# A change to a kernel

A Trainium2 kernel in Tile. Each change is traced through the code before it is run; then its result is given, and at the end why.

## The inputs

From the reference program:

~~~python
kernel_name = 'mk_conv_preact_d4_conv_nchw32_c1f305'
~~~

The reference program's inputs, by name, type and shape:

~~~text
x: float32 [8, 32, 256, 256]
L0_conv_w1r: float32 [32, 32, 32, 32]
L0_conv_w1i: float32 [32, 32, 32, 32]
L0_conv_w2r: float32 [32, 32, 32, 32]
L0_conv_w2i: float32 [32, 32, 32, 32]
L0_conv_bias: float32 [1, 32, 1, 1]
L1_conv_kernel: float32 [5, 5]
L2_conv_weight_ih: float32 [96, 96]
L2_conv_bias_ih: float32 [96]
L2_conv_weight_hh: float32 [96, 32]
L2_conv_bias_hh: float32 [96]
L3_conv_W: float32 [32, 160, 1, 1]
L3_conv_b: float32 [32]
~~~

## The kernel

This version passes the check below. Parts that the changes do not touch are left out, as marked.

~~~python
from contextlib import ExitStack
import numpy as np
import concourse.bass as bass
import concourse.tile as tile
from concourse import mybir
from concourse._compat import with_exitstack
F32 = mybir.dt.float32
AF = mybir.ActivationFunctionType
ALU = mybir.AluOpType
AX = mybir.AxisListType
PSUM = bass.MemoryType.PSUM
DRAM = bass.MemoryType.DRAM
P = 128
B, C, H, W = 8, 32, 256, 256
NG = 16
KM = 32
# ... lines 17 to 22 stand in the diff
    nc = tc.nc
    k = Consts()
    for name in ("fh", "fw", "gw", "eh", "ident", "ident32", "shift", "pair"):
        t = pool.tile(list(d[name].shape), F32, name=f"c_{name}")
        nc.sync.dma_start(out=t, in_=d[name])
        setattr(k, name, t)
    k.mean = pool.tile([P, P], F32, name="c_mean")
    nc.vector.memset(k.mean, 1.0 / P)
    k.mhalf = pool.tile([P, NG], F32, name="c_mhalf")
    nc.vector.memset(k.mhalf, -0.5)
    return k
def finish_stats(tc, pool, psum, k, mv, n, lhsT, tag, ptag="stat", pbufs=1):
    nc = tc.nc
    sq = pool.tile([P, n], F32, name=f"sq_{tag}", tag=f"sq_{tag}")
    nc.vector.tensor_tensor(sq, mv[:, :, 0], mv[:, :, 0], ALU.mult)
    nc.vector.tensor_tensor(mv[:, :, 1], mv[:, :, 1], sq, ALU.add)
    ps = psum.tile([P, n, 2], F32, name=f"stat_{tag}", tag=ptag, bufs=pbufs)
    nc.tensor.matmul(ps, lhsT=lhsT, rhs=mv, start=True, stop=True)
    st = pool.tile([P, n, 2], F32, name=f"st_{tag}", tag=f"st_{tag}")
    nc.vector.tensor_copy(st, ps)
    sq2 = pool.tile([P, n], F32, name=f"sq2_{tag}", tag=f"sq2_{tag}")
    nc.vector.tensor_tensor(sq2, st[:, :, 0], st[:, :, 0], ALU.mult)
    ve = pool.tile([P, n], F32, name=f"ve_{tag}", tag=f"ve_{tag}")
    nc.vector.tensor_tensor(ve, st[:, :, 1], sq2, ALU.subtract)
    nc.vector.tensor_scalar(ve, ve, 0.0, EPS, ALU.max, ALU.add)
    nc.gpsimd.tensor_tensor(st[:, :, 1], ve, k.mhalf[:, :n], ALU.pow)
    return st, ve
def forward_dft(tc, k, d, xfd):
    nc = tc.nc
    x = d["x"]
    CH = 8
    with ExitStack() as ctx:
        xp = ctx.enter_context(tc.tile_pool(name="a1x", bufs=4))
        wk = ctx.enter_context(tc.tile_pool(name="a1w", bufs=2))
        sm = ctx.enter_context(tc.tile_pool(name="a1s", bufs=3))
        ps = ctx.enter_context(tc.tile_pool(name="a1p", bufs=2, space=PSUM))
        ng = CH // 2
        units = [(b, c0) for b in range(B) for c0 in range(0, C, CH)]
        held = {}
        def prepare(u):
            b, c0 = units[u]
            xt = xp.tile([P, 2, CH, W], F32, name=f"xa_{u}", tag="xa")
            for ht in range(2):
                nc.sync.dma_start(
                    out=xt[:, ht],
                    in_=x[b, c0 : c0 + CH, ht * P : (ht + 1) * P, :].rearrange("c p w -> p c w"),
                )
            bs = sm.tile([P, ng, 2, 6], F32, name=f"bs_{u}", tag="bs")
            mv = sm.tile([P, ng, 2], F32, name=f"mv_{u}", tag="mv")
            for g in range(ng):
                for ht in range(2):
                    nc.vector.bn_stats(bs[:, g, ht, :], xt[:, ht, 2 * g : 2 * g + 2, :])
                nc.vector.bn_aggr(mv[:, g, :], bs[:, g])
            st, _ = finish_stats(tc, sm, ps, k, mv, ng, k.mean, "a1")
            for g in range(ng):
                nc.vector.tensor_scalar(
                    xt[:, :, 2 * g : 2 * g + 2, :],
                    xt[:, :, 2 * g : 2 * g + 2, :],
                    st[:, g, 0:1],
                    st[:, g, 1:2],
                    ALU.subtract,
                    ALU.mult,
                )
            held[u] = xt
        def transform(u, s2):
            c0, xt = units[u][1], held.pop(u)
            y = wk.tile([P, 2, 2, CH, KH], F32, name=f"y_{u}", tag="y")
            for q in range(2):
                for wt in range(2):
                    yp = ps.tile([P, 4, 2 * KH], F32, name=f"yp_{u}_{q}_{wt}", tag="yp", bufs=4)
                    for i in range(4):
                        for ht in range(2):
                            nc.tensor.matmul(
                                yp[:, i, :],
                                lhsT=xt[:, ht, 4 * q + i, wt * P : (wt + 1) * P],
                                rhs=k.fh[:, ht, :],
                                start=(ht == 0),
                                stop=(ht == 1),
                            )
                    nc.scalar.copy(
                        y[:, wt, :, 4 * q : 4 * q + 4, :],
                        yp.rearrange("p i (s k) -> p s i k", s=2),
                    )
            sp = ps.tile([P, CH, KH], F32, name=f"sp_{u}", tag="sp")
            for wt in range(2):
                for cs in range(2):
                    nc.tensor.matmul(
                        sp,
                        lhsT=k.fw[:, wt, cs, :],
                        rhs=y[:, wt, cs],
                        start=(wt == 0 and cs == 0),
                        stop=(wt == 1 and cs == 1),
# ... lines 115 to 117 left out
        for u, (b, c0) in enumerate(units):
            if u + 1 < len(units):
                prepare(u + 1)
            if c0 == 0:
                s2 = wk.tile([P, C, KH], F32, name=f"s2_{b}", tag="s2")
            transform(u, s2)
            if c0 + CH == C:
# ... lines 125 to 131 left out
def mix_modes(tc, d, xfd, smd):
    nc = tc.nc
    KC = 4
    HY = KM // 2
    with ExitStack() as ctx:
        wp = ctx.enter_context(tc.tile_pool(name="mw", bufs=3))
        one = ctx.enter_context(tc.tile_pool(name="m1", bufs=1))
        ps = ctx.enter_context(tc.tile_pool(name="mp", bufs=4, space=PSUM))
        xf = one.tile([P, 2, B, KM, KH], F32, name="xf")
        for s in range(2):
            for ri in range(2):
                p0 = 64 * s + 32 * ri
                for ro in range(2):
                    nc.sync.dma_start(out=xf[p0 : p0 + 32, ro], in_=xfd[s, ri ^ ro])
            p0 = 64 * s + 32
            nc.vector.tensor_scalar_mul(xf[p0 : p0 + 32, 0], xf[p0 : p0 + 32, 0], -1.0)
        sm = one.tile([P, 2 * B, HY, KM], F32, name="sm")
        ws = ((d["w1r"], d["w1i"]), (d["w2r"], d["w2i"]))
        n = 0
        for k0 in range(0, KM, KC):
            wt = wp.tile([P, C, KC * KM], F32, name=f"wt_{k0}", tag="wt")
            for s in range(2):
                for ri in range(2):
                    p0 = 64 * s + 32 * ri
                    nc.sync.dma_start(
                        out=wt[p0 : p0 + 32],
                        in_=ws[s][ri][:, :, k0 : k0 + KC, :].rearrange("i o x y -> i o (x y)"),
                    )
            for kp in range(0, KC, 2):
                for s in range(2):
                    r0 = 64 * s
                    mp = ps.tile([P, 2 * B, HY, 2], F32, name=f"mp_{k0}_{kp}_{s}", tag="mp")
                    for yh in range(2):
                        c0 = r0 + 32 * yh
                        for yl in range(HY):
                            ky = yh * HY + yl
                            for j in range(2):
                                kx = k0 + kp + j
                                nc.tensor.matmul(
                                    mp[c0 : c0 + 32, :, yl, j],
                                    lhsT=wt[r0 : r0 + 64, :, (kp + j) * KM + ky],
                                    rhs=xf[r0 : r0 + 64, :, :, ky, kx if s == 0 else KM - kx],
# ... lines 174 to 176 left out
                    dst = sm[r0 : r0 + 64, :, :, k0 + kp : k0 + kp + 2]
                    if n % 2:
                        nc.scalar.copy(dst, mp[r0 : r0 + 64])
                    else:
                        nc.vector.tensor_copy(dst, mp[r0 : r0 + 64])
                    n += 1
        for s in range(2):
            for yh in range(2):
                p0 = 64 * s + 32 * yh
                for ro in range(2):
                    nc.sync.dma_start(
                        out=smd[ro, yh, :, :, :, s, :].rearrange("b y o x -> o (b y) x"),
                        in_=sm[p0 : p0 + 32, ro * B : (ro + 1) * B].rearrange("o b y x -> o (b y) x"),
                    )
def inverse_and_conv(tc, k, d, smd, x2d, stb):
    nc = tc.nc
    x = d["x"]
    CH = 8
    HP = H + 4
    NX = 3
    with ExitStack() as ctx:
        one = ctx.enter_context(tc.tile_pool(name="a2c", bufs=1))
        xp = ctx.enter_context(tc.tile_pool(name="a2x", bufs=3))
        wk = ctx.enter_context(tc.tile_pool(name="a2w", bufs=3))
        sm = ctx.enter_context(tc.tile_pool(name="a2s", bufs=4))
        ps = ctx.enter_context(tc.tile_pool(name="a2p", bufs=2, space=PSUM))
        bias = one.tile([P, C], F32, name="bias0")
        nc.sync.dma_start(out=bias, in_=d["b0"].partition_broadcast(P))
        kb = one.tile([P, 25], F32, name="kb")
        nc.sync.dma_start(out=kb, in_=d["k1"].partition_broadcast(P))
        band = one.tile([P, 5, 192], F32, name="band")
        for dh in range(5):
            for j in range(5):
                kk = kb[:, 5 * dh + j : 5 * dh + j + 1]
                src = k.shift[:, j : j + 192]
                if j == 0:
                    nc.vector.tensor_scalar_mul(band[:, dh, :], src, kk)
                else:
                    nc.vector.scalar_tensor_tensor(band[:, dh, :], src, kk, band[:, dh, :], ALU.mult, ALU.add)
        xns = []
        for i in range(NX):
            t = one.tile([P, 2, 2, HP], F32, name=f"xn_{i}")
            nc.vector.memset(t, 0.0)
            xns.append(t)
        units = [(b, g) for b in range(B) for g in range(NG)]
        chunks, spectra, x1s = {}, {}, {}
        def load(b, c0):
            t = xp.tile([P, 2, CH, W], F32, name=f"xb_{b}_{c0}", tag="xb")
# ... lines 225 to 230 left out
            if c0 == 0:
                t = xp.tile([64, C, 2 * KM], F32, name=f"spec_{b}", tag="spec", bufs=2)
# ... lines 233 to 235 left out
                    )
                spectra[b] = t
        def first(u):
            b, g = units[u]
            c0 = 2 * g // CH * CH
            if (b, c0) not in chunks:
                load(b, c0)
            xt, spec = chunks[b, c0], spectra[b]
            tp = ps.tile([P, 2, W], F32, name=f"tp_{u}", tag="tp")
            for i in range(2):
                for r in range(2):
                    nc.tensor.matmul(
                        tp[64 * r : 64 * r + 64, i, :],
                        lhsT=spec[:, 2 * g + i, :],
                        rhs=k.gw[:, r, :],
                        start=True,
                        stop=True,
                    )
            tt = wk.tile([P, 2, W], F32, name=f"tt_{u}", tag="tt", bufs=2)
            nc.scalar.copy(tt, tp)
            x1 = wk.tile([P, 2, 2, H], F32, name=f"x1_{u}", tag="x1")
            bs = sm.tile([P, 2, 6], F32, name=f"bs1_{u}", tag="bs1")
            for wt in range(2):
                up = ps.tile([P, 2, H], F32, name=f"up_{u}_{wt}", tag="up")
                for i in range(2):
                    nc.tensor.matmul(
                        up[:, i, :], lhsT=tt[:, i, wt * P : (wt + 1) * P], rhs=k.eh, start=True, stop=False
                    )
                    for ht in range(2):
                        nc.tensor.matmul(
                            up[:, i, ht * P : (ht + 1) * P],
                            lhsT=xt[:, ht, (2 * g + i) % CH, wt * P : (wt + 1) * P],
                            rhs=k.ident,
                            start=False,
                            stop=(ht == 1),
                        )
                for i in range(2):
                    nc.scalar.activation(
                        x1[:, wt, i, :], up[:, i, :], AF.Identity, bias=bias[:, 2 * g + i : 2 * g + i + 1]
                    )
                nc.vector.bn_stats(bs[:, wt, :], x1[:, wt])
            mv = sm.tile([P, 1, 2], F32, name=f"mv1_{u}", tag="mv1")
            nc.vector.bn_aggr(mv[:, 0, :], bs)
            st, _ = finish_stats(tc, sm, ps, k, mv, 1, k.mean, "a2")
            nc.vector.tensor_scalar(
                xns[u % NX][:, :, :, 2 : 2 + H], x1, st[:, 0, 0:1], st[:, 0, 1:2], ALU.subtract, ALU.mult
            )
            x1s[u] = x1
        def second(u):
            b, g = units[u]
            xn, x1 = xns[u % NX], x1s.pop(u)
            vp = [ps.tile([P, 2, H], F32, name=f"vp_{u}_{wt}", tag="vp", bufs=3) for wt in range(2)]
            def own(wt, dh):
                nc.tensor.matmul(
                    vp[wt],
                    lhsT=band[:, dh, 32:160],
                    rhs=xn[:, wt, :, dh : dh + H],
                    start=(dh == 0),
                    stop=(dh == 4),
                )
            for wt in range(2):
                for dh in range(4):
                    own(wt, dh)
            for dh in range(5):
                nc.tensor.matmul(
                    vp[0][96:128],
                    lhsT=band[0:32, dh, 0:32],
                    rhs=xn[0:32, 1, :, dh : dh + H],
                    start=False,
                    stop=False,
                )
                nc.tensor.matmul(
                    vp[1][0:32],
                    lhsT=band[96:128, dh, 160:192],
                    rhs=xn[96:128, 0, :, dh : dh + H],
                    start=False,
                    stop=False,
                )
            for wt in range(2):
                own(wt, 4)
# ... lines 316 to 338 stand in the diff
        for u in range(n):
            if u + 1 < n:
                first(u + 1)
            stats[u] = second(u)
            if u >= 1:
                third(u - 1, stats.pop(u - 1))
        third(n - 1, stats.pop(n - 1))
def recurrence(tc, k, d, x2d, x3d, ckd, stb, mv3):
    nc = tc.nc
# ... lines 348 to 481 stand in the diff
        op = ctx.enter_context(tc.tile_pool(name="co", bufs=3))
        ps = ctx.enter_context(tc.tile_pool(name="cp", bufs=2, space=PSUM))
        w3 = one.tile([P, 5, C], F32, name="w3")
        b3 = one.tile([P, 1], F32, name="b3")
        for j in range(4):
# ... lines 487 to 504 stand in the diff
        for i in range(4):
            q = slice(32 * i, 32 * i + 32)
            nc.vector.tensor_copy(sel[q, :, i], shift[q])
        bp = ps.tile([P, 2, 4], F32, name="bp", tag="o0")
        nc.tensor.matmul(
            bp.rearrange("p b i -> p (b i)"),
            lhsT=wsum.rearrange("p j o -> p (j o)"),
            rhs=sel.rearrange("p b i -> p (b i)"),
            start=True,
            stop=True,
# ... lines 515 to 540 stand in the diff
        for bi in range(NB - 1, -1, -1):
            if bi > 0:
# ... lines 543 to 585 stand in the diff
                ot = op.tile([P, 4, 2 * H], F32, name=f"ot_{bi}_{b2}", tag="ot")
                for i in range(4):
                    nc.scalar.activation(ot[:, i], pts[i], AF.Identity, bias=bres[:, b2, i : i + 1])
                nc.scalar.dma_start(out=out[bi, b2], in_=ot)
@with_exitstack
def kernel_body(ctx: ExitStack, tc: tile.TileContext, d: dict, out: bass.AP):
# ... lines 592 to 604 stand in the diff
    recurrence(tc, k, d, x2d, x3d, ckd, stb, mv3)
    maxima_and_mix(tc, k, d, x3d, ckd, mv3, out)
def constants():
    n = np.arange(256)
    kh = np.arange(KH)
    ky = np.arange(KM)
    def angle(f, t):
        return 2.0 * np.pi * (np.outer(f, t) % 256) / 256.0
    a = angle(n, kh)
    fh = np.concatenate([np.cos(a), np.sin(a)], 1).reshape(2, P, 2 * KH).transpose(1, 0, 2)
    b = angle(n, ky)
    co, si = np.cos(b), np.sin(b)
    fw = np.stack([np.concatenate([co, -si, co, -si], 1), np.concatenate([-si, -co, si, co], 1)], 1)
    fw = fw.reshape(2, P, 2, P).transpose(1, 0, 2, 3)
    c = np.where(ky == 0, 1.0, 2.0)[:, None] / (H * W)
    co, si = np.cos(b).T * c, np.sin(b).T * c
    gw = np.concatenate([np.stack([co, si], 1), np.stack([-si, co], 1)], 0)
    f = np.concatenate([np.arange(KM), np.arange(-KM, 0)])
    e = angle(f, n)
    eh = np.concatenate([np.cos(e), -np.sin(e)], 0)
# ... lines 625 to 632 stand in the diff
    a = {name: np.asarray(v) for name, v in inputs.items()}
    laid = {
        "x": a["x"],
        "w1r": a["L0_conv_w1r"],
        "w1i": a["L0_conv_w1i"],
        "w2r": a["L0_conv_w2r"],
        "w2i": a["L0_conv_w2i"],
        "b0": a["L0_conv_bias"].reshape(C),
        "k1": a["L1_conv_kernel"].reshape(25),
        "wihT": a["L2_conv_weight_ih"].T,
        "bih": np.tile(a["L2_conv_bias_ih"].reshape(3, C).T, (4, 1)),
        "whhT": a["L2_conv_weight_hh"].T,
        "bhh": np.tile(a["L2_conv_bias_hh"].reshape(3, C).T, (4, 1)),
        "w3T": a["L3_conv_W"].reshape(C, 5 * C).T,
        "b3": a["L3_conv_b"],
    }
    return {name: np.ascontiguousarray(v) for name, v in laid.items()} | constants()
def kernel(**inputs):
    import concourse.bacc as _bacc
    from concourse.bass_utils import run_bass_kernel_spmd as _run
    nc = _bacc.Bacc("TRN2", target_bir_lowering=False, num_devices=1)
    arrays, d = {}, {}
    for name, a in arrays_of(inputs).items():
        arrays[f"in_{name}_dram"] = a
        d[name] = nc.dram_tensor(
            f"in_{name}_dram", a.shape, mybir.dt.from_np(a.dtype), kind="ExternalInput"
        ).ap()
    out = nc.dram_tensor("out_0_dram", (W // 8, 2, P, 4, 2 * H), F32, kind="ExternalOutput").ap()
# ... lines 661 to 665 stand in the diff
~~~

## The check

Each version is built for the chip and then run in the instruction-level simulator with its race detector on. The run must end, and the outputs must be finite and agree with the reference within bounds. A version can fail by a data race, a semaphore race, a deadlock, NaN or inf, wrong values, a read of memory that it has not written, or a refusal by the build. The simulator fills memory that was never written with NaN and refuses most reads of bytes that still belong to an earlier tile. Tile gives a tile its slot at its first write; tiles of one tag take their slots in the order in which the code first writes them, while other ready work may be reordered; a deadlock over slots is found when the kernel is built.

## Change 1, to the kernel above

~~~diff
--- before.py
+++ after.py
@@ -17,6 +17,9 @@
 KH = KM + 1
 EPS = 1e-5
 BIG = 3.0e38
+BEHIND = mybir.DependencyInfo(mybir.DependencyClass.NoSync, mybir.DependencyReason.DATA)
+A = 4
+Q = H // A
 class Consts:
     pass
 def load_consts(tc, pool, d):
@@ -316,23 +319,31 @@
             x2 = wk.tile([P, 2, 2, H], F32, name=f"x2_{u}", tag="x2")
             bs = sm.tile([P, 2, 6], F32, name=f"bs2_{u}", tag="bs2")
             for wt in range(2):
-                nc.vector.tensor_tensor(x2[:, wt], vp[wt], x1[:, wt], ALU.add)
+                for i in range(2):
+                    nc.vector.tensor_tensor(
+                        x2[:, wt, i].rearrange("p (a q) -> p a q", a=A),
+                        vp[wt][:, i].rearrange("p (q a) -> p a q", a=A),
+                        x1[:, wt, i].rearrange("p (q a) -> p a q", a=A),
+                        ALU.add,
+                    )
                 nc.vector.bn_stats(bs[:, wt, :], x2[:, wt])
             for wt in range(2):
-                nc.gpsimd.dma_start(
-                    out=x2d[b, 2 * g : 2 * g + 2, wt * P : (wt + 1) * P, :].rearrange("c p h -> p c h"),
-                    in_=x2[:, wt],
-                )
+                for i in range(2):
+                    nc.sync.dma_start(
+                        out=x2d[b, :, 2 * g + i, wt * P : (wt + 1) * P, :].rearrange("a p q -> p a q"),
+                        in_=x2[:, wt, i].rearrange("p (a q) -> p a q", a=A),
+                    )
             return bs
         def third(u, bs):
             b, g = units[u]
             mv = sm.tile([P, 1, 2], F32, name=f"mv2_{u}", tag="mv2")
             nc.vector.bn_aggr(mv[:, 0, :], bs)
             st, _ = finish_stats(tc, sm, ps, k, mv, 1, k.mean, "a3")
-            col = (b % 4) * C + 2 * g
-            nc.vector.tensor_copy(
-                stb[:, b // 4, :, col : col + 2], st[:, 0, :].unsqueeze(2).to_broadcast([P, 2, 2])
-            )
+            for kind in range(2):
+                nc.vector.tensor_copy(
+                    stb[:, kind, b, :, 2 * g : 2 * g + 2],
+                    st[:, 0, kind : kind + 1].unsqueeze(2).to_broadcast([P, A, 2]),
+                )
         n = len(units)
         stats = {}
         first(0)
@@ -348,134 +359,186 @@
     WB = 8
     NB = W // WB
     NH = 4
+    NC = 2
+    BC = B // NC
     with ExitStack() as ctx:
         one = ctx.enter_context(tc.tile_pool(name="bc", bufs=1))
-        blk = ctx.enter_context(tc.tile_pool(name="bb", bufs=3))
+        blk = ctx.enter_context(tc.tile_pool(name="bb", bufs=2))
         wk = ctx.enter_context(tc.tile_pool(name="bw", bufs=2))
-        ps = ctx.enter_context(tc.tile_pool(name="bp", bufs=2, space=PSUM))
-        wih = one.tile([P, 3, 3, P], F32, name="wih")
-        whh = one.tile([P, 3, P], F32, name="whh")
-        nc.vector.memset(wih, 0.0)
-        nc.vector.memset(whh, 0.0)
-        for j in range(4):
-            q = slice(32 * j, 32 * j + 32)
-            for t in range(3):
-                nc.sync.dma_start(
-                    out=wih[q, t, :, q],
-                    in_=d["wihT"][32 * t : 32 * t + 32, :].rearrange("c (g o) -> c g o", g=3),
-                )
-            nc.sync.dma_start(out=whh[q, :, q], in_=d["whhT"].rearrange("c (g o) -> c g o", g=3))
+        ps = ctx.enter_context(tc.tile_pool(name="bp", bufs=1, space=PSUM))
+        def rows(i):
+            return slice(32 * i, 32 * i + 32)
+        wih = one.tile([P, 3, 3, C], F32, name="wih")
+        whh = one.tile([P, 3, C], F32, name="whh")
+        wmain = one.tile([P, 3, P], F32, name="wmain")
+        nc.vector.memset(wmain, 0.0)
+        for i in range(A):
+            nc.sync.dma_start(out=wih[rows(i)], in_=d["wihT"].rearrange("(t c) (g o) -> c t g o", t=3, g=3))
+            nc.sync.dma_start(out=whh[rows(i)], in_=d["whhT"].rearrange("c (g o) -> c g o", g=3))
+            for j in range(A):
+                if abs(i - j) < 2 and (i, j) not in ((1, 2), (2, 1)):
+                    t = i - j + 1
+                    nc.sync.dma_start(
+                        out=wmain[rows(i), :, rows(j)],
+                        in_=d["wihT"][32 * t : 32 * t + 32].rearrange("c (g o) -> c g o", g=3),
+                    )
         bih = one.tile([P, 3], F32, name="bih")
         bhh = one.tile([P, 3], F32, name="bhh")
         nc.sync.dma_start(out=bih, in_=d["bih"])
         nc.sync.dma_start(out=bhh, in_=d["bhh"])
         brz = one.tile([P, 2], F32, name="brz")
         nc.vector.tensor_tensor(brz, bih[:, 0:2], bhh[:, 0:2], ALU.add)
-        sc = one.tile([P, 2, 2], F32, name="sc2")
-        scp = ps.tile([P, 2, 2], F32, name="scp", tag="r")
-        for b2 in range(2):
-            for kind in range(2):
+        scp = ps.tile([P, 2, B], F32, name="scp", tag="r0")
+        for kind in range(2):
+            for b in range(B):
                 nc.tensor.matmul(
-                    scp[:, b2, kind : kind + 1],
-                    lhsT=stb[:, b2, kind, :],
+                    scp[:, kind, b : b + 1],
+                    lhsT=stb[:, kind, b].rearrange("p a c -> p (a c)"),
                     rhs=k.ident[:, 0:1],
                     start=True,
                     stop=True,
                 )
+        sc = one.tile([P, 2, B], F32, name="sc2")
         nc.vector.tensor_copy(sc, scp)
-        shift = one.tile([P, 2], F32, name="shift2")
-        nc.vector.scalar_tensor_tensor(shift, sc[:, :, 0], -1.0, sc[:, :, 1], ALU.mult, ALU.mult)
-        hs = [[one.tile([P, H + 2], F32, name=f"hs_{b2}_{i}") for i in range(NH)] for b2 in range(2)]
+        shift = one.tile([P, B], F32, name="shift2")
+        nc.vector.scalar_tensor_tensor(shift, sc[:, 0], -1.0, sc[:, 1], ALU.mult, ALU.mult)
+        hs = [[one.tile([P, BC, Q + 2], F32, name=f"hs_{x}_{i}") for i in range(NH)] for x in range(NC)]
         for t in hs[0] + hs[1]:
             nc.vector.memset(t, 0.0)
-        bst = one.tile([P, 2, W // 2, 6], F32, name="bst")
-        blocks = {}
+        bst = one.tile([P, B, NB, 6], F32, name="bst")
+        raws, norms, psums = {}, {}, {}
         def load(bi):
-            got = []
-            for b2 in range(2):
-                t = blk.tile([P, WB, H], F32, name=f"xw_{bi}_{b2}", tag=f"xw{b2}")
-                nc.sync.dma_start(
-                    out=t,
-                    in_=x2d[4 * b2 : 4 * b2 + 4, :, bi * WB : (bi + 1) * WB, :].rearrange(
-                        "b c w h -> (b c) w h"
-                    ),
-                )
-                xn = blk.tile([P, WB, H], F32, name=f"xc_{bi}_{b2}", tag=f"xc{b2}", bufs=2)
-                nc.scalar.activation(
-                    xn, t, AF.Identity, bias=shift[:, b2 : b2 + 1], scale=sc[:, b2, 1:2]
-                )
-                got.append((t, xn))
-            blocks[bi] = got
-        def step(bi, wi, b2):
-            w = bi * WB + wi
-            raw, xn = blocks[bi][b2]
-            cur = xn[:, wi, :]
-            new = hs[b2][w % NH][:, 1 : 1 + H]
+            t = blk.tile([P, B, WB, Q], F32, name=f"xw_{bi}", tag="xw", bufs=4)
+            nc.sync.dma_start(
+                out=t.rearrange("p b w q -> p b (w q)"),
+                in_=x2d[:, :, :, bi * WB : (bi + 1) * WB, :].rearrange("b a c w q -> (a c) b (w q)"),
+            )
+            raws[bi] = t
+            norms[bi] = blk.tile([P, B, WB, Q], F32, name=f"xn_{bi}", tag="xn")
+        def normalise(bi, b):
+            nc.scalar.activation(
+                norms[bi][:, b], raws[bi][:, b], AF.Identity, bias=shift[:, b : b + 1], scale=sc[:, 1, b : b + 1]
+            )
+        def mm(out, i, j, lhsT, rhs, start, stop):
+            return nc.tensor.matmul(out[rows(j)], lhsT=lhsT, rhs=rhs[rows(i)], start=start, stop=stop)
+        R, Z, N = 0, 1, 2
+        GATES = ((R, "r"), (Z, "z"), (N, "ni"))
+        CROSS = ((0, 3, 0, 0), (2, 2, 1, 1), (0, 1, 2, 1), (2, 0, 3, 2))
+        def own(n, gate):
+            w, x = divmod(n, NC)
+            if w >= W:
+                return
+            key = ("r", "z", "nh")[gate]
+            out = psums[n, key] = ps.tile([P, BC, Q], F32, name=f"{key}_{n}", tag=f"{key}{x}")
+            cur = norms[w // WB][:, x * BC : (x + 1) * BC, w % WB, :]
+            for i in range(A):
+                mm(out, i, i, whh[rows(i), gate, :], cur, True, gate == N)
+        sem = tc.alloc_semaphore("own_parts")
+        dones = {}
+        def done(n):
+            dones[n] = tc.keep_in_program_order(nc.tensor.drain().then_inc(sem, 1))
+        def main(n, prev):
+            for gate, key in GATES:
+                if gate == N:
+                    psums[n, key] = ps.tile([P, BC, Q], F32, name=f"ni_{n}", tag=f"ni{n % NC}")
+                nc.tensor.matmul(
+                    psums[n, key], lhsT=wmain[:, gate, :], rhs=prev[:, :, 1 : 1 + Q], start=gate == N, stop=False
+                )
+        def cross(n, prev):
+            for gate, key in GATES:
+                for t, i, j, q0 in CROSS:
+                    ins = mm(psums[n, key], i, j, wih[rows(i), t, gate, :], prev[:, :, q0 : q0 + Q], False, True)
+                    if (gate, i) == (R, 3):
+                        ins._wait_ge(sem, n - NC + 1)
+                        tc.add_manual_dep(ins.ins, dones.pop(n).ins.name, BEHIND, reason="row groups of a bank")
+                own(n + 1, gate)
+            done(n + 1)
+        def step(w, x):
+            bi, wi = w // WB, w % WB
+            bs = slice(x * BC, (x + 1) * BC)
+            raw, cur = raws[bi][:, bs, wi, :], norms[bi][:, bs, wi, :]
+            new = hs[x][w % NH][:, :, 1 : 1 + Q]
             if w == 0:
                 nc.vector.tensor_copy(new, cur)
             else:
-                prev = hs[b2][(w - 1) % NH]
-                rp = ps.tile([P, H], F32, name=f"r_{w}_{b2}", tag="r")
-                zp = ps.tile([P, H], F32, name=f"z_{w}_{b2}", tag="z")
-                ni = ps.tile([P, H], F32, name=f"ni_{w}_{b2}", tag="ni")
-                nh = ps.tile([P, H], F32, name=f"nh_{w}_{b2}", tag="nh")
-                nc.tensor.matmul(rp, lhsT=whh[:, 0, :], rhs=cur, start=True, stop=False)
-                nc.tensor.matmul(zp, lhsT=whh[:, 1, :], rhs=cur, start=True, stop=False)
-                nc.tensor.matmul(nh, lhsT=whh[:, 2, :], rhs=cur, start=True, stop=True)
-                for gate, out in ((0, rp), (2, ni), (1, zp)):
-                    for t in range(3):
-                        nc.tensor.matmul(
-                            out,
-                            lhsT=wih[:, t, gate, :],
-                            rhs=prev[:, t : t + H],
-                            start=(gate == 2 and t == 0),
-                            stop=(t == 2),
-                        )
-                r = wk.tile([P, H], F32, name=f"rs_{w}_{b2}", tag=f"rs{b2}")
-                z = wk.tile([P, H], F32, name=f"zs_{w}_{b2}", tag=f"zs{b2}")
-                n = wk.tile([P, H], F32, name=f"n_{w}_{b2}", tag=f"n{b2}")
-                nc.scalar.activation(r, rp, AF.Sigmoid, bias=brz[:, 0:1])
-                nc.vector.scalar_tensor_tensor(n, nh, bhh[:, 2:3], r, ALU.add, ALU.mult)
-                nc.vector.tensor_tensor(n, ni, n, ALU.add)
+                n, prev = NC * w + x, hs[x][(w - 1) % NH]
+                if n == NC:
+                    for gate in (R, Z, N):
+                        own(n, gate)
+                    done(n)
+                main(n, prev)
+                cross(n, prev)
+                p = {g: psums.pop((NC * w + x, g)) for g in ("r", "z", "ni", "nh")}
+                r = wk.tile([P, BC, Q], F32, name=f"rs_{w}_{x}", tag=f"rs{x}")
+                z = wk.tile([P, BC, Q], F32, name=f"zs_{w}_{x}", tag=f"zs{x}")
+                n = wk.tile([P, BC, Q], F32, name=f"n_{w}_{x}", tag=f"n{x}")
+                a = wk.tile([P, BC, Q], F32, name=f"a_{w}_{x}", tag=f"a{x}")
+                nc.scalar.activation(r, p["r"], AF.Sigmoid, bias=brz[:, 0:1])
+                nc.vector.scalar_tensor_tensor(n, p["nh"], bhh[:, 2:3], r, ALU.add, ALU.mult)
+                nc.vector.tensor_tensor(n, p["ni"], n, ALU.add)
+                nc.scalar.activation(z, p["z"], AF.Sigmoid, bias=brz[:, 1:2])
                 nc.scalar.activation(n, n, AF.Tanh, bias=bih[:, 2:3])
-                nc.scalar.activation(z, zp, AF.Sigmoid, bias=brz[:, 1:2])
-                nc.vector.tensor_tensor(n, n, cur, ALU.subtract)
+                nc.vector.scalar_tensor_tensor(a, z, 1.0, cur, ALU.subtract, ALU.mult)
+                late()
                 nc.vector.tensor_tensor(n, n, z, ALU.mult)
-                nc.vector.tensor_tensor(new, n, cur, ALU.add)
-            nc.gpsimd.tensor_tensor(raw[:, wi, :], raw[:, wi, :], new, ALU.add)
-        carry = [None, None]
+                nc.vector.tensor_tensor(new, n, a, ALU.subtract)
+            nc.gpsimd.tensor_tensor(raw, raw, new, ALU.add)
+        pieces = []
+        def late():
+            if pieces:
+                pieces.pop(0)()
+        carry = [None]
+        def finish(bi):
+            raw = raws.pop(bi)
+            nc.sync.dma_start(
+                out=x3d[:, :, :, bi * WB : (bi + 1) * WB, :].rearrange("b a c w q -> (a c) b (w q)"),
+                in_=raw.rearrange("p b w q -> p b (w q)"),
+            )
+            for b in range(B):
+                pieces.append(
+                    lambda b=b: nc.vector.bn_stats(bst[:, b, bi, :], raw[:, b].rearrange("p w q -> p (w q)"))
+                )
+            if bi + 1 == NB:
+                return
+            m4 = wk.tile([P, B, 4, Q], F32, name=f"m4_{bi}", tag="m4", bufs=1)
+            m2 = wk.tile([P, B, 2, Q], F32, name=f"m2_{bi}", tag="m2", bufs=1)
+            cm = wk.tile([P, B, Q], F32, name=f"cm_{bi}", tag="cm", bufs=3)
+            for i in range(4):
+                s = slice(2 * i, 2 * i + 2)
+                pieces.append(
+                    lambda s=s: nc.vector.tensor_tensor(m4[:, s], raw[:, s, 0:4], raw[:, s, 4:8], ALU.max)
+                )
+            for i in range(2):
+                s = slice(4 * i, 4 * i + 4)
+                pieces.append(lambda s=s: nc.vector.tensor_tensor(m2[:, s], m4[:, s, 0:2], m4[:, s, 2:4], ALU.max))
+            pieces.append(lambda: nc.vector.tensor_tensor(cm, m2[:, :, 0], m2[:, :, 1], ALU.max))
+            def end():
+                if carry[0] is not None:
+                    nc.vector.tensor_tensor(cm, cm, carry[0], ALU.max)
+                carry[0] = cm
+                nc.sync.dma_start(out=ckd[bi + 1].rearrange("b a c q -> (a c) b q"), in_=cm)
+            pieces.append(end)
         load(0)
+        for b in range(B):
+            normalise(0, b)
         for bi in range(NB):
             if bi + 1 < NB:
                 load(bi + 1)
             for wi in range(WB):
-                for b2 in range(2):
-                    step(bi, wi, b2)
-            for b2 in range(2):
-                raw = blocks[bi][b2][0]
-                nc.sync.dma_start(
-                    out=x3d[4 * b2 : 4 * b2 + 4, :, bi * WB : (bi + 1) * WB, :].rearrange(
-                        "b c w h -> (b c) w h"
-                    ),
-                    in_=raw,
-                )
-                for j in range(WB // 2):
-                    nc.vector.bn_stats(bst[:, b2, bi * (WB // 2) + j, :], raw[:, 2 * j : 2 * j + 2, :])
-                if bi + 1 < NB:
-                    cm = wk.tile([P, H], F32, name=f"cm_{bi}_{b2}", tag=f"cm{b2}", bufs=3)
-                    nc.vector.tensor_reduce(cm, raw.rearrange("p w h -> p h w"), AX.X, ALU.max)
-                    if carry[b2] is not None:
-                        nc.vector.tensor_tensor(cm, cm, carry[b2], ALU.max)
-                    carry[b2] = cm
-                    nc.sync.dma_start(out=ckd[b2, bi + 1], in_=cm)
-            del blocks[bi]
-        for b2 in range(2):
-            nc.vector.bn_aggr(mv3[:, b2, :], bst[:, b2])
+                for x in range(NC):
+                    step(bi * WB + wi, x)
+                if bi + 1 < NB and wi < WB // 2:
+                    for b in (2 * wi, 2 * wi + 1):
+                        normalise(bi + 1, b)
+            finish(bi)
+        while pieces:
+            late()
+        for b in range(B):
+            nc.vector.bn_aggr(mv3[:, b, :], bst[:, b])
 def maxima_and_mix(tc, k, d, x3d, ckd, mv3, out):
     nc = tc.nc
     WB = 8
     NB = W // WB
-    NJ = 4
     with ExitStack() as ctx:
         one = ctx.enter_context(tc.tile_pool(name="cc", bufs=1))
         blk = ctx.enter_context(tc.tile_pool(name="cb", bufs=2))
@@ -487,18 +550,22 @@
             q = slice(32 * j, 32 * j + 32)
             nc.sync.dma_start(out=w3[q], in_=d["w3T"].rearrange("(t c) o -> c t o", t=5))
             nc.sync.dma_start(out=b3[q], in_=d["b3"].unsqueeze(1))
-        st, _ = finish_stats(tc, one, ps, k, mv3, 2, k.pair, "c", "o1", 2)
+        sta, _ = finish_stats(tc, one, ps, k, mv3, B, k.pair, "c", "o1", 2)
+        st = one.tile([P, 2, 2], F32, name="st3")
+        for i in range(4):
+            q = slice(32 * i, 32 * i + 32)
+            nc.vector.tensor_copy(st[q], sta[q, i::4, :])
         shift = one.tile([P, 2], F32, name="shift3")
         nc.vector.scalar_tensor_tensor(shift, st[:, :, 0], -1.0, st[:, :, 1], ALU.mult, ALU.mult)
         wsc = one.tile([P, 2, 5, C], F32, name="wsc")
         for b2 in range(2):
             nc.vector.tensor_scalar_mul(wsc[:, b2], w3, st[:, b2, 1:2])
             nc.vector.tensor_tensor(wsc[:, b2, 0], wsc[:, b2, 0], k.ident32, ALU.add)
-        wsum = one.tile([P, NJ, C], F32, name="wsum")
+        wsum = one.tile([P, A, C], F32, name="wsum")
         nc.vector.tensor_tensor(wsum[:, 0], w3[:, 0], w3[:, 1], ALU.add)
         for t in range(2, 5):
             nc.vector.tensor_tensor(wsum[:, 0], wsum[:, 0], w3[:, t], ALU.add)
-        for j in range(1, NJ):
+        for j in range(1, A):
             nc.vector.tensor_copy(wsum[:, j], wsum[:, 0])
         sel = one.tile([P, 2, 4], F32, name="sel")
         nc.vector.memset(sel, 0.0)
@@ -515,26 +582,33 @@
         )
         bres = one.tile([P, 2, 4], F32, name="bres")
         nc.vector.tensor_scalar_add(bres, bp, b3[:, 0:1])
-        cut = one.tile([P, 2, H], F32, name="cut")
-        nc.vector.memset(cut, BIG)
-        nc.vector.memset(cut[:, 0, 0:1], -BIG)
-        nc.vector.memset(cut[:, 1, H - 1 : H], -BIG)
-        cuts = one.tile([P, 2, WB, H], F32, name="cuts")
-        nc.vector.tensor_copy(cuts, cut.unsqueeze(2).to_broadcast([P, 2, WB, H]))
-        cutf = cuts.rearrange("p s w h -> p s (w h)")
+        QP = Q + 2
+        cuts = one.tile([P, 2, 2 * WB, QP], F32, name="cuts")
+        nc.vector.memset(cuts, BIG)
+        nc.vector.memset(cuts[:, 0, :, 0:1], -BIG)
+        nc.vector.memset(cuts[:, 1, :, QP - 1 : QP], -BIG)
+        cutf = cuts.rearrange("p s w q -> p s (w q)")
+        tops = [one.tile([P, 2, WB, QP], F32, name=f"top_{i}") for i in range(2)]
+        for t in tops:
+            nc.vector.memset(t, -BIG)
         xs, cks = {}, {}
         def load(bi):
-            xt = blk.tile([P, 2, WB, H], F32, name=f"x3_{bi}", tag="x3", bufs=3)
+            xt = blk.tile([P, 2, A, WB, Q], F32, name=f"x3_{bi}", tag="x3", bufs=2)
             w0 = bi * WB
             for b2 in range(2):
-                nc.sync.dma_start(
-                    out=xt[:, b2],
-                    in_=x3d[4 * b2 : 4 * b2 + 4, :, w0 : w0 + WB, :].rearrange("b c w h -> (b c) w h"),
-                )
+                for i in range(4):
+                    nc.sync.dma_start(
+                        out=xt[32 * i : 32 * i + 32, b2].rearrange("p a w q -> p a (w q)"),
+                        in_=x3d[4 * b2 + i, :, :, w0 : w0 + WB, :].rearrange("a c w q -> c a (w q)"),
+                    )
             xs[bi] = xt
             if bi > 0:
-                ck = blk.tile([P, 2, H], F32, name=f"ck_{bi}", tag="ck", bufs=3)
-                nc.sync.dma_start(out=ck, in_=ckd[:, bi].rearrange("b p h -> p b h"))
+                ck = blk.tile([P, 2, A, Q], F32, name=f"ck_{bi}", tag="ck", bufs=3)
+                for b2 in range(2):
+                    for i in range(4):
+                        nc.sync.dma_start(
+                            out=ck[32 * i : 32 * i + 32, b2], in_=ckd[bi, 4 * b2 + i].rearrange("a c q -> c a q")
+                        )
                 cks[bi] = ck
         after = None
         load(NB - 1)
@@ -543,43 +617,55 @@
                 load(bi - 1)
             xt = xs.pop(bi)
             ck = cks.pop(bi, None)
-            fwd = blk.tile([P, 2, WB, H], F32, name=f"fw_{bi}", tag="fw")
-            rev = blk.tile([P, 2, WB, H], F32, name=f"rv_{bi}", tag="rv")
+            fwd = blk.tile([P, 2, A, WB, Q], F32, name=f"fw_{bi}", tag="fw")
+            rev = blk.tile([P, 2, A, WB, Q], F32, name=f"rv_{bi}", tag="rv")
             if ck is not None:
-                nc.vector.tensor_tensor(fwd[:, :, 0, :], ck, xt[:, :, 0, :], ALU.max)
+                nc.vector.tensor_tensor(fwd[:, :, :, 0, :], ck, xt[:, :, :, 0, :], ALU.max)
             else:
-                nc.vector.tensor_copy(fwd[:, :, 0, :], xt[:, :, 0, :])
+                nc.vector.tensor_copy(fwd[:, :, :, 0, :], xt[:, :, :, 0, :])
             for w in range(1, WB):
-                nc.vector.tensor_tensor(fwd[:, :, w, :], fwd[:, :, w - 1, :], xt[:, :, w, :], ALU.max)
+                nc.vector.tensor_tensor(fwd[:, :, :, w, :], fwd[:, :, :, w - 1, :], xt[:, :, :, w, :], ALU.max)
             if after is not None:
-                nc.vector.tensor_tensor(rev[:, :, WB - 1, :], after, xt[:, :, WB - 1, :], ALU.max)
+                nc.vector.tensor_tensor(rev[:, :, :, WB - 1, :], after, xt[:, :, :, WB - 1, :], ALU.max)
             else:
-                nc.vector.tensor_copy(rev[:, :, WB - 1, :], xt[:, :, WB - 1, :])
+                nc.vector.tensor_copy(rev[:, :, :, WB - 1, :], xt[:, :, :, WB - 1, :])
             for w in range(WB - 2, -1, -1):
-                nc.vector.tensor_tensor(rev[:, :, w, :], rev[:, :, w + 1, :], xt[:, :, w, :], ALU.max)
-            after = rev[:, :, 0, :]
-            downs, ups = [], []
-            for b2 in range(2):
-                xf = xt[:, b2].rearrange("p w h -> p (w h)")
-                down = blk.tile([P, WB * H], F32, name=f"dn_{bi}_{b2}", tag="dn", bufs=2)
-                up = blk.tile([P, WB * H], F32, name=f"up_{bi}_{b2}", tag="up", bufs=2)
-                nc.vector.tensor_tensor_scan(down, cutf[:, 0, :], xf, -BIG, ALU.min, ALU.max)
-                nc.vector.tensor_tensor_scan(
-                    up[:, ::-1], cutf[:, 1, ::-1], xf[:, ::-1], -BIG, ALU.min, ALU.max
-                )
-                downs.append(down.rearrange("p (w h) -> p w h", w=WB))
-                ups.append(up.rearrange("p (w h) -> p w h", w=WB))
+                nc.vector.tensor_tensor(rev[:, :, :, w, :], rev[:, :, :, w + 1, :], xt[:, :, :, w, :], ALU.max)
+            after = rev[:, :, :, 0, :]
+            x = [xt[:, :, a] for a in range(A)]
+            down = blk.tile([P, 3, 2, WB, Q], F32, name=f"dn_{bi}", tag="dn", bufs=1)
+            up = blk.tile([P, 3, 2, WB, Q], F32, name=f"up_{bi}", tag="up", bufs=1)
+            top = tops[bi % 2]
+            dq = blk.tile([P, 2, WB, QP], F32, name=f"dq_{bi}", tag="dq", bufs=1)
+            uq = blk.tile([P, 2, WB, QP], F32, name=f"uq_{bi}", tag="uq", bufs=1)
+            tt = nc.vector.tensor_tensor
+            tt(down[:, 1], x[0], x[1], ALU.max)
+            tt(up[:, 1], x[2], x[3], ALU.max)
+            tt(top[:, :, :, 1 : 1 + Q], down[:, 1], up[:, 1], ALU.max)
+            df, uf, tf = (t.rearrange("p b w q -> p (b w q)") for t in (dq, uq, top))
+            nc.vector.tensor_tensor_scan(df, cutf[:, 0], tf, -BIG, ALU.min, ALU.max)
+            nc.vector.tensor_tensor_scan(uf[:, ::-1], cutf[:, 1, ::-1], tf[:, ::-1], -BIG, ALU.min, ALU.max)
+            before, after4 = dq[:, :, :, 0:Q], uq[:, :, :, 2 : 2 + Q]
+            tt(down[:, 0], before, x[0], ALU.max)
+            tt(down[:, 1], before, down[:, 1], ALU.max)
+            tt(down[:, 2], down[:, 1], x[2], ALU.max)
+            tt(up[:, 2], after4, x[3], ALU.max)
+            tt(up[:, 1], after4, up[:, 1], ALU.max)
+            tt(up[:, 0], up[:, 1], x[1], ALU.max)
+            downs = [down[:, 0], down[:, 1], down[:, 2], dq[:, :, :, 1 : 1 + Q]]
+            ups = [uq[:, :, :, 1 : 1 + Q], up[:, 0], up[:, 1], up[:, 2]]
             for b2 in range(2):
                 pts = [ps.tile([P, 2 * H], F32, name=f"o_{bi}_{b2}_{i}", tag=f"o{i}") for i in range(4)]
-                terms = ((0, xt[:, b2]), (3, fwd[:, b2]), (4, rev[:, b2]), (1, downs[b2]), (2, ups[b2]))
+                fws, rvs = [fwd[:, :, a] for a in range(A)], [rev[:, :, a] for a in range(A)]
+                terms = ((0, x), (3, fws), (4, rvs), (1, downs), (2, ups))
                 for n, (t, src) in enumerate(terms):
-                    for j in range(NJ):
+                    for j in range(A):
                         for i in range(4):
                             q = slice(32 * i, 32 * i + 32)
                             nc.tensor.matmul(
-                                pts[i][32 * j : 32 * j + 32, :],
+                                pts[i][32 * j : 32 * j + 32].rearrange("p (w q) -> p w q", q=Q),
                                 lhsT=wsc[q, b2, t, :],
-                                rhs=src[q, 2 * j : 2 * j + 2, :].rearrange("p w h -> p (w h)"),
+                                rhs=src[j][q, b2],
                                 start=(n == 0),
                                 stop=(n == 4),
                             )
@@ -592,13 +678,13 @@
     pool = ctx.enter_context(tc.tile_pool(name="const", bufs=1))
     dram = ctx.enter_context(tc.tile_pool(name="scratch", bufs=1, space=DRAM))
     k = load_consts(tc, pool, d)
-    stb = pool.tile([P, 2, 2, P], F32, name="stb")
-    mv3 = pool.tile([P, 2, 2], F32, name="mv3")
+    stb = pool.tile([P, 2, B, A, C], F32, name="stb")
+    mv3 = pool.tile([P, B, 2], F32, name="mv3")
     xfd = dram.tile([2, 2, C, B, KM, KH], F32, name="xfd")
     smd = dram.tile([2, 2, B, KM // 2, C, 2, KM], F32, name="smd")
-    x2d = dram.tile([B, C, W, H], F32, name="x2d")
-    x3d = dram.tile([B, C, W, H], F32, name="x3d")
-    ckd = dram.tile([2, W // 8, P, H], F32, name="ckd")
+    x2d = dram.tile([B, A, C, W, Q], F32, name="x2d")
+    x3d = dram.tile([B, A, C, W, Q], F32, name="x3d")
+    ckd = dram.tile([W // 8, B, A, C, Q], F32, name="ckd")
     forward_dft(tc, k, d, xfd)
     mix_modes(tc, d, xfd, smd)
     inverse_and_conv(tc, k, d, smd, x2d, stb)
@@ -625,8 +711,8 @@
     ident = np.eye(P)
     ident32 = np.tile(np.eye(C), (4, 1))
     shift = (np.arange(P)[:, None] == np.arange(196)[None, :] - 34).astype(np.float64)
-    i = np.arange(P) // 2
-    pair = 0.5 * (i[:, None] == i[None, :])
+    i = np.arange(P) % C // 2
+    pair = (i[:, None] == i[None, :]) / 8.0
     both = {"fh": fh, "fw": fw, "gw": gw, "eh": eh, "ident": ident, "ident32": ident32, "shift": shift, "pair": pair}
     return {name: np.ascontiguousarray(v, dtype=np.float32) for name, v in both.items()}
 def arrays_of(inputs):
@@ -661,5 +747,5 @@
     with tile.TileContext(nc) as tc:
         kernel_body(tc, d, out)
     r = _run(nc, [arrays], core_ids=[0])
-    y = r.results[0]["out_0_dram"].reshape(W // 8, 2, 4, C, 4, 2, H)
-    return np.ascontiguousarray(y.transpose(1, 4, 3, 6, 0, 2, 5)).reshape(B, C, H, W)
+    y = r.results[0]["out_0_dram"].reshape(W // 8, 2, A, C, 4, 8, Q)
+    return np.ascontiguousarray(y.transpose(1, 4, 3, 6, 2, 0, 5)).reshape(B, C, H, W)
~~~

### Trace

1. The diff, hunk by hunk.
- Constants `BEHIND`, `A = 4`, `Q = 64`.
- `second`: x2 is written as (a q) with h = q*4 + a; stores move from gpsimd to sync, one per i. `third`: `stb[:, kind, b, :, 2g:2g+2]`.
- `recurrence`: h is split over four 32-row groups (a, c), two chains of 4 batches, PSUM tags r0, r1, z0, z1, ni0, ni1, nh0, nh1 with bufs=1, row-group matmuls, semaphore `own_parts`, a drain with `then_inc`, `_wait_ge`, deferred `pieces`.
- `maxima_and_mix`: stats over B, `cuts` of width 66, `tops`, quarter scans, strided matmul operands.
- `kernel_body`, `constants` and the output layout follow the new shapes.

2. Layout of x2. `vp[wt][:, i]` viewed "(q a) -> a q" puts h = 4q + a at slot (a, q). The store sends a to x2d dim 1: `x2d[b, :, c, w, :]` is [A, 128, Q], rearranged to p a q. The shapes agree. `bn_stats` reads 2*256 = 512 elements, as before. Each add has one PSUM input. In `third`, the source [P, 1] becomes [P, 4, 2] through unsqueeze(2) and broadcast: `st[:, 0, kind:kind+1]` is [P, 1], unsqueeze(2) gives [P, 1, 1], and the destination is [P, 4, 2]. This closes.

3. Statistics. `scp[:, kind, b]` is stb[:, kind, b].T times column 0 of the identity, which picks row 0 for each (a, c). All columns of scp are single start/stop groups and nothing accumulates across them. scp uses tag r0, 64 bytes in one bank. Eight tags with bufs=1 fill eight banks. The tile r0 for n = 2 takes the slot after the `sc` copy.

4. Halo indices. Row group i holds h = 4q + i. Output group j needs h-1, h, h+1, thus input offset t-1. For t and j the input group is j+t-1. For wmain, `t = i - j + 1` agrees, with rhs at 1:1+Q. Pairs with |i-j| < 2, excluding (1,2) and (2,1), leave the diagonal, (0,1), (1,0), (2,3), (3,2). CROSS has (t=0, i=3, j=0, q0=0): h-1 of group 0 is group 3 at q-1, right. (2, 2, 1, 1): j=1, t=2, i=2, right. (0, 1, 2, 1): j=2, t=0, i=1, right. (2, 0, 3, 2): j=3, next is group 0 at q+1, q0=2, right. Columns 0 and 65 of hs stay zero from the memset, which gives the edges.

5. Accumulation bits. `own` writes out rows i for each i with start=True: the zero region is the bank by the quadrant written, so each quadrant clears separately. `main` then adds over all 128 with start False for r and z; ni starts with True, clearing all quadrants. Cross adds with start False. nh has start and stop in `own`. Could two groups be open in one bank and quadrant? Each tag owns its bank, so no.

6. Row tiles in one bank. Does a matmul on rows i and columns j collide with another row tile writing the same bank? The Trainium skill's PSUM page says that different row tiles must not access one bank at once, and measures the collision on bank by quadrant. `own` writes four diagonal tiles, each in its own quadrant, but in different row groups. CROSS also writes four different quadrants from four different row groups: (3,0), (2,1), (1,2), (0,3). Within each gate no quadrant repeats. The same page's measured collision between row tiles is in one bank and one quadrant. The quoted guide speaks of the bank as a whole. What of own(n) followed by main(n)? main uses all 128 rows, so it shares every row group with each small tile; MATMULs start and complete in order by the TensorE page, and full-row tiles overlap every row group. Cross after main is the same.

7. Now own against cross in one bank. cross(n) calls `own(n + 1, gate)` on the other chain's tags, x = (n+1) % 2. Cross for gate R of n writes bank r{x}; own(n+1, R) writes r{1-x}. Between them the banks differ. Then cross Z writes z{x}, and so on. Next, main(n+1) lies between own(n+1) and cross(n+1) in code order. But can Tile reorder? Different-chain work on the same queue may be reordered: is main(n+1) bound between own(n+1) and cross(n+1)? For gates R and Z all three write the same tile on TensorE, so their overlap tracking keeps queue order. For R, own writes quadrant j, main writes all quadrants, cross writes quadrant j. Order holds.

8. Semaphore `own_parts`. done(2) is emitted after own(2, ...) and raises the count to 1. cross(2): the ins with gate R, i=3 waits on n - NC + 1 = 1, then `dones.pop(2)` gives an ordering edge. done(3) at the end of cross(2) brings 2; cross(3) waits 2. Last: n = 511. own(512) returns at w = 256, done(512) still increments and nobody waits. cross(511) waits 510; increments by then are done(2..511) = 510. The chain is consistent. Which condition fires: in CROSS the first entry has i = 3, so the first cross matmul of R carries the wait.

9. Can this wait deadlock? The waiting matmul sits on PE, and the increment sits on PE in the drain placed earlier by `keep_in_program_order` and the BEHIND edge. The drain is before the wait in the queue, so it is met. Maximum value 511; the Trainium skill gives no limit for it. Does each drain's increment order with the next? One engine, in order, only increments, and no clear in the kernel. A wait of ≥ n-1 cannot be met by other than the (n-1)th increment, as all come from drains kept in program order.

10. Does the wait cover the own tiles of gate Z and N? The drain of done(n) follows all three own calls of n, at the end of cross(n-1). Main comes after it. Does the drain order cross R(n-1) against others? Cross(n-1) R tiles are followed by the other bank, and r{x} is next written by own(n+1) inside cross(n), after its tile is released by the sigmoid read, which waits on their completion. Good.

11. Slots. own(n+1, R) takes r{1-x} inside cross(n), needing r_{n-1} to be read by the sigmoid of step n-1. Those reads were emitted before and depend on cross(n-1), which is earlier. nh of n+1 needs the read of nh_{n-1}, which is earlier too. ni_n needs the read of ni_{n-2}. No cycle. At first, own(2) with tag r0 and own(3) with r1 are both clean; step w=0 uses no PSUM.

12. Norms across blocks. own(n+1) at w+1 in a new block: step(7, x=1) has n = 15, own(16) reads norms[1][:, 0:4, 0]. load(1) ran at the head of block 0, and `normalise` for all eight b ran at wi 0..3. Written. At the last block, own(512) returns. norms has bufs=2: xn_{bi+1} is first written in block bi, freed from xn_{bi-1}, whose last readers are step reads in the previous block. xw bufs=4: raw of bi is needed by late pieces.

13. Pieces. finish queues 8 bn_stats + 4 + 2 + 1 + 1 = 16; late() is called once per step, 16 per block, so the queue empties just within the next block. Block 0 has 14 calls with an empty queue. `a` is tensor scalar op: (z-1)*cur; n = tanh*z; new = n - a = z*tanh + (1-z)*cur. Right. The last block queues 8 and `while pieces` drains them. cm bufs=3: carry reads the previous one. Closure variable `raw`, `m4`, `cm` are per call of finish. `bi` in the first lambda belongs to finish, so it is fixed. bn_stats takes 512 elements. m4: [P,2,4,Q] from raw[:, s, 0:4], right.

14. SBUF space in recurrence: xw 4*16 KiB = 64, xn 32, m4 8, m2 4, cm 6, bst 8*32*6*4 = 6 KiB, hs 8*1056 = 8.25 KiB, wk four tiles *2 chains*2*1 KiB = 16, weights about 3.1, plus constants (stb 8 KiB and under 10 more). Roughly 165 KiB, well inside. Maxima: x3 2*16, fw 32, rv 32, dn 12, up 12, dq 4.125, uq 4.125, cuts 2*16*66*4 = 8.25, tops 8.25, ck 3*2 = 6, ot 3*8 = 24. With x3 the sum is 174.75 KiB, plus weights about 2.5 and constants about 18: near 196 KiB, under 208.

15. Maxima. `sta[q, i::4, :]` on b gives b = i and 4+i, i.e. b2 = 0, 1. `pair` averages the two channels over 4 a-groups, 1/8 each: right. Scan: top holds -BIG at pads; cut -BIG at position 0 resets, down at q slot = max over quads up to q; `before` is shifted by one. down[1] is max(x0, x1) then with before; down[2] adds x2; full is dq. Up is symmetric, cut at position 65 seen first in reverse. Pad 65 in the forward scan carries on and is reset at 0. The in-place tt writes at the same address. Matmul: rhs `src[j][q, b2]` is [32, 8, 64] = 512; downs have layout [P, 2, WB, Q], xt[:, :, a] the same. Output j = a, w, q matches the reshape 4(i), 2... `ot` is [P=(a c), i, (w q)]: out reshaped (bi, b2, A, C, i, w, Q), transposed to b2, i, C, Q, A, bi, w: h = 4q + a, w = 8bi + w. Right.

16. Row tiles in this last loop: for each j, four i write four different pts banks, and j+1 returns to bank i with the same row tile. This pairs one row tile with one bank, so nothing collides.

17. Forecast. The riskiest access is the row-group tiles of one bank in `own` and CROSS against each other. Quadrants differ inside a gate, main spans the array, and the drain with `_wait_ge(sem, n - NC + 1)` orders the own parts before cross. No fault was followed to failure; what remains open is how strictly the checker reads the per-bank row-tile rule.

Verdict before the run: it passes the check (chance of passing: 72 in 100).

### Result

The version passed the check. It also gave the right result on a Trainium2 chip.

## Why change 1 passed

A near version was refused by the build:

~~~text
ValueError: I-17568: Engine Pool is invalid for TensorScalarPtr instruction. Must be DVE. A scalar_tensor_tensor runs only on the Vector engine (DVE), and the compiler refuses the program. Use nc.vector.scalar_tensor_tensor
  line 749, in kernel: kernel_body(tc, d, out)
  line 692, in kernel_body: recurrence(tc, k, d, x2d, x3d, ckd, stb, mv3)
  line 528, in recurrence: step(bi * WB + wi, x)
  line 479, in step: nc.gpsimd.scalar_tensor_tensor(a, z, 1.0, cur, ALU.subtract, ALU.mult)
~~~

From that version to this one (the hunks that bear on the fault; 5 others are left out):

~~~diff
--- before.py
+++ after.py
@@ -416,43 +420,38 @@
                 norms[bi][:, b], raws[bi][:, b], AF.Identity, bias=shift[:, b : b + 1], scale=sc[:, 1, b : b + 1]
             )
-        def turn(bi):
-            t = blk.tile([P, B, WB, Q], F32, name=f"xt_{bi}", tag="xt")
-            for i in range(2):
-                nc.sync.dma_start(out=t[64 * i : 64 * i + 64], in_=norms[bi][64 - 64 * i : 128 - 64 * i])
-            turned[bi] = t
         def mm(out, i, j, lhsT, rhs, start, stop):
-            nc.tensor.matmul(out[rows(j)], lhsT=lhsT, rhs=rhs[rows(i)], start=start, stop=stop)
-        def own(w, x, gate):
+            return nc.tensor.matmul(out[rows(j)], lhsT=lhsT, rhs=rhs[rows(i)], start=start, stop=stop)
+        R, Z, N = 0, 1, 2
+        GATES = ((R, "r"), (Z, "z"), (N, "ni"))
+        CROSS = ((0, 3, 0, 0), (2, 2, 1, 1), (0, 1, 2, 1), (2, 0, 3, 2))
+        def own(n, gate):
+            w, x = divmod(n, NC)
             if w >= W:
                 return
-            if (w, x) not in psums:
-                psums[w, x] = {
-                    g: ps.tile([P, BC, Q], F32, name=f"{g}_{w}_{x}", tag=f"{g}{x}") for g in ("r", "z", "ni", "nh")
-                }
-            out = psums[w, x][("r", "z", "nh")[gate]]
-            cur = turned[w // WB][:, x * BC : (x + 1) * BC, w % WB, :]
-            for j in range(A):
-                i = (j + 2) % A
-                mm(out, i, j, whh[rows(i), gate, :], cur, True, gate == 2)
-        def gates(w, x, prev):
-            p = psums[w, x]
-            nxt = (w, 1) if x == 0 else (w + 1, 0)
-            nc.tensor.matmul(p["r"], lhsT=wmr, rhs=prev[:, :, 1 : 1 + Q], start=False, stop=True)
-            def tap(gate, i, j, t, start, stop):
-                out = p[("r", "z", "ni")[gate]]
-                mm(out, i, j, wih[rows(i), t, gate, :], prev[:, :, t : t + Q], start, stop)
-            R, Z, N = 0, 1, 2
-            for slot, og in enumerate((0, 2, 1)):
-                for j in range(A):
-                    before, after = (j + 3) % A, (j + 1) % A
-                    if j == 3:
-                        b_, o_, a_ = ((N, Z, R), (None, N, Z), (Z, None, N))[slot]
-                    else:
-                        b_, o_, a_ = ((R if j == 0 else None, Z, N), (Z, N, None), (N, None, Z))[slot]
-                    for t, i, g in ((0, before, b_), (1, j, o_), (2, after, a_)):
-                        if g is None:
-                            continue
-                        tap(g, i, j, t, g == N and slot == 0, slot == 2 or g == R)
-                own(*nxt, og)
+            key = ("r", "z", "nh")[gate]
+            out = psums[n, key] = ps.tile([P, BC, Q], F32, name=f"{key}_{n}", tag=f"{key}{x}")
+            cur = norms[w // WB][:, x * BC : (x + 1) * BC, w % WB, :]
+            for i in range(A):
+                mm(out, i, i, whh[rows(i), gate, :], cur, True, gate == N)
+        sem = tc.alloc_semaphore("own_parts")
+        dones = {}
+        def done(n):
+            dones[n] = tc.keep_in_program_order(nc.tensor.drain().then_inc(sem, 1))
+        def main(n, prev):
+            for gate, key in GATES:
+                if gate == N:
+                    psums[n, key] = ps.tile([P, BC, Q], F32, name=f"ni_{n}", tag=f"ni{n % NC}")
+                nc.tensor.matmul(
+                    psums[n, key], lhsT=wmain[:, gate, :], rhs=prev[:, :, 1 : 1 + Q], start=gate == N, stop=False
+                )
+        def cross(n, prev):
+            for gate, key in GATES:
+                for t, i, j, q0 in CROSS:
+                    ins = mm(psums[n, key], i, j, wih[rows(i), t, gate, :], prev[:, :, q0 : q0 + Q], False, True)
+                    if (gate, i) == (R, 3):
+                        ins._wait_ge(sem, n - NC + 1)
+                        tc.add_manual_dep(ins.ins, dones.pop(n).ins.name, BEHIND, reason="row groups of a bank")
+                own(n + 1, gate)
+            done(n + 1)
         def step(w, x):
             bi, wi = w // WB, w % WB
@@ -462,10 +461,13 @@
             if w == 0:
                 nc.vector.tensor_copy(new, cur)
-                if x == 1:
-                    for gate in (0, 2, 1):
-                        own(1, 0, gate)
             else:
-                gates(w, x, hs[x][(w - 1) % NH])
-                p = psums.pop((w, x))
+                n, prev = NC * w + x, hs[x][(w - 1) % NH]
+                if n == NC:
+                    for gate in (R, Z, N):
+                        own(n, gate)
+                    done(n)
+                main(n, prev)
+                cross(n, prev)
+                p = {g: psums.pop((NC * w + x, g)) for g in ("r", "z", "ni", "nh")}
                 r = wk.tile([P, BC, Q], F32, name=f"rs_{w}_{x}", tag=f"rs{x}")
                 z = wk.tile([P, BC, Q], F32, name=f"zs_{w}_{x}", tag=f"zs{x}")
@@ -477,5 +479,5 @@
                 nc.scalar.activation(z, p["z"], AF.Sigmoid, bias=brz[:, 1:2])
                 nc.scalar.activation(n, n, AF.Tanh, bias=bih[:, 2:3])
-                nc.gpsimd.scalar_tensor_tensor(a, z, 1.0, cur, ALU.subtract, ALU.mult)
+                nc.vector.scalar_tensor_tensor(a, z, 1.0, cur, ALU.subtract, ALU.mult)
                 late()
                 nc.vector.tensor_tensor(n, n, z, ALU.mult)
~~~

The near version's message names the rule: a `scalar_tensor_tensor` "runs only on the Vector engine (DVE)". Its line was `nc.gpsimd.scalar_tensor_tensor(a, z, 1.0, cur, ALU.subtract, ALU.mult)`. This version writes the same operation as `nc.vector.scalar_tensor_tensor(a, ...)`, on SBUF operands `z`, `cur` and `a`. The Pool work left in `step`, `nc.gpsimd.tensor_tensor(raw, raw, new, ALU.add)`, is a plain two-input add in SBUF.

The build refusal hides whatever the near version's other matmul scheme would have done; that is not run.

The riskiest place in the accepted code is different. In the r and z banks, quadrant j is written by `own` from row group j and by `CROSS` from row group 3 - j. The Trainium skill's PSUM page says that two row tiles writing one bank and quadrant at once collide. Here `main`, which spans all 128 rows, lies between them. `nc.tensor.drain().then_inc(sem, 1)` and `ins._wait_ge(sem, n - NC + 1)` also hold the first cross matmul back until the own parts are finished. The chip run gave the right result. How much the drain adds beyond `main` is left open; no run without it is shown.

The trace in hindsight. The forecast was right. Steps 6 to 10 decided it: `own`, drain, `main`, then cross, with waits 1 at n = 2 and 510 at n = 511, against 511 increments in all.

Step 11 is false in "are both clean": tag r0 earlier held `scp`, so `own(2)` follows the copy into `sc`, as step 3 says.

Step 13 checks the algebra of `a` but never its engine, the point on which the near version was refused. Steps 7 and 9 lean on unprinted behaviour of the builder for ordering and `keep_in_program_order`.

The pass settles step 17's doubt about the simulator's row-tile rule; the chip run gave right values. The sums in step 14, about 165 and 196 KiB, hold on recount.

To carry over. When a change adds a fused elementwise operation, check that its exact instruction is legal on the engine named, beside operands and memory. When it adds row-group matmuls into one PSUM bank, list the row group and quadrant of each writer and what separates them.
